# A change to a kernel

A Trainium2 kernel in raw Bass. Each change is traced through the code before it is run; then its result is given, and at the end why.

## The inputs

From the reference program:

~~~python
kernel_name = 'mk_recurrent_d1_jaxref_r8_bcf1b4'
_drawn_inputs = setup_inputs
def setup_inputs(seed: int=0):
    np.random.seed(seed)
    _w = jnp.asarray
    def _L0_attn_setup():
        import jax, jax.numpy as jnp
        import numpy as np
        import math
        B, T, D = (4, 512, 128)
        H, DK, DV, C = (8, 128, 128, 64)
        def _rms_norm(x, eps=1e-06):
            return x * jax.lax.rsqrt(jnp.mean(x * x, axis=-1, keepdims=True) + eps)
        key = jax.random.key(seed)
        ks = jax.random.split(key, 7)
        s = 0.02
        return {'x': jax.random.normal(ks[0], (B, T, D), jnp.float32), 'Wq': jax.random.normal(ks[1], (H * DK, D), jnp.float32) * s, 'Wk': jax.random.normal(ks[2], (H * DK, D), jnp.float32) * s, 'Wv': jax.random.normal(ks[3], (H * DV, D), jnp.float32) * s, 'Wg': jax.random.normal(ks[4], (H, D), jnp.float32) * s, 'bg': jnp.full((H,), 3.0, jnp.float32), 'Wo': jax.random.normal(ks[5], (D, H * DV), jnp.float32) * s, 'qk_gain': jnp.asarray(4.0, jnp.float32)}
    _L0_attn_in = _L0_attn_setup()
    def _L0_ffn_setup():
        import jax, jax.numpy as jnp
        import numpy as np
        DIM = 128
        def _reference_tuple_inner(x, W_r, W_k, W_v, mu_r, mu_k):
            B, T, C = x.shape
            x_prev = jnp.concatenate([jnp.zeros((B, 1, C), x.dtype), x[:, :-1, :]], axis=1)
            xr = mu_r * x + (1.0 - mu_r) * x_prev
            xk = mu_k * x + (1.0 - mu_k) * x_prev
            r = jax.nn.sigmoid(jnp.einsum('btc,dc->btd', xr, W_r))
            k = jnp.einsum('btc,dc->btd', xk, W_k)
            k_act = jnp.square(jax.nn.relu(k))
            out = r * jnp.einsum('btc,dc->btd', k_act, W_v)
            new_state = x[:, -1, :]
            return (out, new_state)
        key = jax.random.key(seed)
        ks = jax.random.split(key, 6)
        B, T, C = (8, 256, DIM)
        x = jax.random.normal(ks[0], (B, T, C), dtype=jnp.float32)
        s = 1.0 / np.sqrt(C)
        W_r = jax.random.uniform(ks[1], (C, C), jnp.float32, -s, s)
        W_k = jax.random.uniform(ks[2], (C, C), jnp.float32, -s, s)
        W_v = jax.random.uniform(ks[3], (C, C), jnp.float32, -s, s)
        mu_r = jax.random.uniform(ks[4], (C,), jnp.float32)
        mu_k = jax.random.uniform(ks[5], (C,), jnp.float32)
        return {'x': x, 'W_r': W_r, 'W_k': W_k, 'W_v': W_v, 'mu_r': mu_r, 'mu_k': mu_k}
    _L0_ffn_in = _L0_ffn_setup()
    _d = {'L0_attn_x': _L0_attn_in['x'], 'L0_attn_Wq': _L0_attn_in['Wq'], 'L0_attn_Wk': _L0_attn_in['Wk'], 'L0_attn_Wv': _L0_attn_in['Wv'], 'L0_attn_Wg': _L0_attn_in['Wg'], 'L0_attn_bg': _L0_attn_in['bg'], 'L0_attn_Wo': _L0_attn_in['Wo'], 'L0_attn_qk_gain': _L0_attn_in['qk_gain'], 'L0_ffn_W_r': _L0_ffn_in['W_r'], 'L0_ffn_W_k': _L0_ffn_in['W_k'], 'L0_ffn_W_v': _L0_ffn_in['W_v'], 'L0_ffn_mu_r': _L0_ffn_in['mu_r'], 'L0_ffn_mu_k': _L0_ffn_in['mu_k']}
    _x0 = _d['L0_attn_x']
    _d['L0_attn_x'] = jax.random.normal(jax.random.fold_in(jax.random.key(seed), 1), (16, 512, 128), dtype=_x0.dtype)
    del _x0
    return _d
def setup_inputs(seed=0):
    import zlib
    import numpy as np
    out = dict(_drawn_inputs(seed))
    spreads = {'L0_attn_bg': (3.0, 0.6)}
    factors = {'L0_attn_Wg': 42.917}
    for name, (base, spread) in spreads.items():
        noise = np.random.default_rng([zlib.crc32(name.encode()), seed]).standard_normal(out[name].shape)
        drawn = base * np.exp(spread * noise) if base else spread * noise
        out[name] = jnp.asarray(drawn.astype(out[name].dtype))
    for name, factor in factors.items():
        out[name] = (out[name] * factor).astype(out[name].dtype)
    return out
~~~

## The kernel

This version passes the check below. Parts that the changes do not touch are left out, as marked.

~~~python
from contextlib import ExitStack
import numpy as np
import concourse.bass as bass
from concourse import mybir
F32 = mybir.dt.float32
F32R = mybir.dt.float32r
BF16 = mybir.dt.bfloat16
ALU = mybir.AluOpType
ACT = mybir.ActivationFunctionType
AX = mybir.AxisListType
P = 128
CH = 64
BANK = 512
# ... lines 14 to 16 left out
def build(nc, x, Wq, Wk, Wv, Wg, bg, Wo, gain, Wr, Wkf, Wvf, mu_r, mu_k, out):
    NSEQ, T, D = x.shape
    H = Wg.shape[0]
    DK = Wq.shape[0] // H
    NT = T // P
    HW = H * D
    HB = BANK // D
    assert D == P and DK == P and T == BANK and H == 2 * HB and NT == 4 and NSEQ % 2 == 0
    SCALE = 1.0 / float(np.sqrt(DK))
    NR = 2 * H
    with ExitStack() as ctx:
# ... lines 28 to 31 left out
        def bank(name, n=1):
            return ctx.enter_context(nc.psum_tensor(name, [P, n * BANK], F32))
        def sem(name):
            return ctx.enter_context(nc.semaphore(name))
        wqk_in = sb("wqk_in", [P, 2 * H, D])
        wq_in, wk_in = wqk_in[:, 0:H, :], wqk_in[:, H:2 * H, :]
        wv_in = sb("wv_in", [P, H, D])
        wo_in = sb("wo_in", [P, HW])
        wg_in = sb("wg_in", [H, D])
        ffn_in = sb("ffn_in", [P, 3, D])
# ... lines 42 to 52 left out
        woT = sb("woT", [P, H, D])
        small_wT = sb("small_wT", [P, 3 * D + H])
        w_hi = sb("w_hi", [P, 3 * HW], F32R)
        w_lo = sb("w_lo", [P, 3 * HW], F32R)
        a_hi = sb("a_hi", [P, HW], F32R)
        a_lo = sb("a_lo", [P, HW], F32R)
        xs = pair("xs", [P, NT, D])
# ... lines 60 to 63 left out
        xn = pair("xn", [P, NT, D])
        xT = pair("xT", [P, 1 + T])
        xT_hi = pair("xT_hi", [P, T], F32R)
# ... lines 67 to 78 left out
        gT = pair("gT", [P, T])
# ... lines 80 to 83 left out
        decay = pair("decay", [P, 2, NT, H])
        q_decay = pair("q_decay", [P, NT, H, 2])
        sgT = sb("sgT", [P, T])
        y = sb("y", [P, NT, D])
# ... lines 88 to 94 left out
        partsT = pair("partsT", [P, P], BF16)
        vp = pair("vp", [P, HW])
# ... lines 97 to 107 left out
        state = sb("state", [P, H, D])
        PJ = [bank("PJ0"), bank("PJ1")]
        SC = bank("SC", 2)
        BK = [bank("BK0"), bank("BK1")]
        OUT = bank("OUT")
        MI = bank("MI")
        SCh = SC[:, :].rearrange("p (h s) -> p h s", h=H)
        MI16 = MI[:, :].bitcast(BF16)
# ... lines 116 to 142 left out
        decay_ready = sem("decay_ready")
# ... lines 144 to 157 left out
        gT_ready = sem("gT_ready")
        proj_filled = sem("proj_filled")
        proj_read = sem("proj_read")
# ... lines 161 to 165 left out
        partsT_filled = sem("partsT_filled")
        partsT_ready = sem("partsT_ready")
# ... lines 168 to 183 left out
        attT_filled = sem("attT_filled")
        attT_ready = sem("attT_ready")
        cross_done = sem("cross_done")
        av_done = sem("av_done")
        incr_filled = sem("incr_filled")
        state_ready = sem("state_ready")
        sg_ready = sem("sg_ready")
        outT_filled = sem("outT_filled")
        y_ready = sem("y_ready")
        block = ctx.enter_context(nc.Block())
        def need(eng, s, n):
# ... lines 195 to 211 stand in the diff
            with eng.Fori(1, NSEQ // 2 - 1) as i:
                run(i * 2, 0, False)
                run(i * 2 + 1, 1, False)
            run(NSEQ - 2, 0, False)
            run(NSEQ - 1, 1, True)
        SPLIT_JOBS = (0, 1, 2, 3, 7, 8, 9, 10)
        def split_dst(n, hi):
            cols = {0: 0, 1: BANK, 2: HW, 3: HW + BANK, 9: 2 * HW, 10: 2 * HW + BANK}
            if n in cols:
                t, c = (w_hi if hi else w_lo), cols[n]
            else:
                t, c = (a_hi if hi else a_lo), (n - 7) * BANK
            return t[:, c:c + BANK]
        @block.sync
        def _(sp):
# ... lines 227 to 232 left out
            for n, w in enumerate((Wr, Wkf, Wvf)):
# ... lines 234 to 239 left out
            def run(s, par, last):
                known = isinstance(s, int)
                if not (known and s + 2 >= NSEQ):
# ... lines 243 to 251 left out
            sp.wait_ge(y_ready, NSEQ)
            sp.dma_start(out[NSEQ - 1].rearrange("(j p) d -> p j d", p=P), y[:, :, :]).then_inc(y_out, 16)
            sp.wait_ge(y_out, 16 * NSEQ)
        NWEIGHTS = 16 * 12
        @block.tensor
        def _(pe):
# ... lines 258 to 260 left out
            for n in range(11):
                need(pe, setup_read, n - 1)
                pb = PJ[n % 2]
                if n < 4:
                    w = (wq_in, wk_in)[n // 2]
                    for i in range(HB):
                        last = pe.transpose(pb[:, i * D:(i + 1) * D], w[:, (n % 2) * HB + i, :], ident[:, :])
                elif n < 6:
                    for i in range(HB):
                        h = (n - 4) * HB + i
                        last = pe.transpose(pb[:, i * D:(i + 1) * D], wo_in[:, h * D:(h + 1) * D], ident[:, :])
                elif n == 6:
                    for i in range(3):
                        pe.transpose(pb[:, i * D:(i + 1) * D], ffn_in[:, i, :], ident[:, :])
                    last = pe.transpose(pb[:, 3 * D:3 * D + H], wg_in[:, :], ident[0:H, 0:H])
                elif n < 9:
                    for i in range(HB):
                        h = (n - 7) * HB + i
                        last = pe.matmul(pb[:, i * D:(i + 1) * D], wq_in[:, h, :], wk_in[:, h, :],
                                         start=True, stop=True)
                else:
                    for i in range(HB):
                        h = (n - 9) * HB + i
                        last = pe.matmul(pb[:, i * D:(i + 1) * D], wv_in[:, h, :], woT[:, h, :],
# ... lines 285 to 291 left out
            def z_stage(s, par):
                pe.wait_ge(xhi_ready, s + 1)
                for j in range(NT):
                    last = pe.matmul(MI[:, j * H:(j + 1) * H], xT[par][:, 1 + j * P:1 + (j + 1) * P],
                                     small_wT[:, 3 * D:3 * D + H], start=True, stop=True)
# ... lines 297 to 303 left out
            def r_stage(s):
                pe.wait_ge(decay_ready, s + 1)
                pe.wait_ge(xrk_ready, s + 1)
                pe.matmul(MI[:, :], small_wT[:, 0:D], xr[:, :], start=True, stop=True).then_inc(r_filled, 1)
            def k_stage(s):
                pe.wait_ge(rexp_ready, s + 1)
                pe.matmul(MI[:, :], small_wT[:, D:2 * D], xk[:, :], start=True, stop=True).then_inc(k_filled, 1)
            def v_stage(s):
                pe.wait_ge(kact_ready, s + 1)
                pe.wait_ge(partsT_ready, s * NT + 2)
                pe.matmul(MI[:, :], small_wT[:, 2 * D:3 * D], k_act[:, :], start=True, stop=True)\
                    .then_inc(v_filled, 1)
            def product(n, pb, hi_lo_pairs):
                need(pe, proj_read, n - 1)
                for i, (lhsT, rhs) in enumerate(hi_lo_pairs):
                    last = pe.matmul(pb[:, :], lhsT, rhs, start=(i == 0), stop=(i == len(hi_lo_pairs) - 1))
                last.then_inc(proj_filled, 1)
            def p_stage(s, par, hs, first_job):
                pe.wait_ge(xlo_ready, s + 1)
                for i, h in enumerate(hs):
                    cols = slice(h * D, (h + 1) * D)
                    product(first_job + i, PJ[h % 2], [(a_hi[:, cols], xT_hi[par][:, :]), (a_hi[:, cols], xT_lo[par][:, :]),
# ... lines 326 to 334 stand in the diff
                    last = pe.matmul(dst[:, i * P:(i + 1) * P], pick[:, j0 + i, :], partsT[b % 2][:, :],
                                     start=True, stop=True)
                return last
            def turn(b, g):
                pe.wait_ge(att_a_ready, g + 1)
                pe.wait_ge(att_b_ready, g + 1)
                for half in range(2):
                    for h in range(half * HB, (half + 1) * HB):
                        last = pe.transpose(SC[:, h * P:(h + 1) * P], att[b][:, h, :], ident[:, :])
# ... lines 344 to 350 stand in the diff
                    if h % HB == 0:
                        pe.wait_ge(attT_ready, g * 2 + 1 + h // HB)
                    last = pe.matmul(OUT[:, j * P:(j + 1) * P], vp[j % 2][:, h * D:(h + 1) * D],
                                     attT[j % 2][:, h, :], start=(j == 0 and h == 0), stop=(h == H - 1))
                last.then_inc(av_done, 1)
            def finish(s):
                pe.wait_ge(sg_ready, s + 1)
                for j in range(NT):
                    last = pe.transpose(OUT[:, j * P:(j + 1) * P], sgT[:, j * P:(j + 1) * P], ident[:, :])
                last.then_inc(outT_filled, 1)
            pe.wait_ge(setup_read, 11)
            xT_stage(0, 0)
            z_stage(0, 0)
            gate_stage(0)
# ... lines 365 to 371 stand in the diff
                    nxt = not (last_s and j == NT - 1)
                    np_, nj = (par, j + 1) if j < NT - 1 else (1 - par, 0)
                    if nxt:
                        if j == NT - 1:
                            pe.wait_ge(xlo_ready, s + 2)
                        project(np_, nj, job(s, j, 0), (0,))
                    pe.wait_ge(parts_ready, g + 1)
                    if j == 0:
                        pe.wait_ge(krelu_ready, s + 1)
                        need(pe, partsT_ready, g)
                    elif j == 2:
                        if last_s:
                            pe.wait_ge(ffn_ready, s + 1)
                        else:
                            pe.wait_ge(xhi_ready, s + 2)
                    elif j == 3 and not last_s:
                        pe.wait_ge(decay_ready, s + 2)
                    else:
# ... lines 390 to 402 stand in the diff
                    elif not (isinstance(s, int) and s == 0):
                        attend(s - 1, 1 - par, NT - 1)
                    for half in range(2):
                        spread(SC[:, half * BANK:(half + 1) * BANK], H + half * HB, j).then_inc(krms_filled, 1)
# ... lines 407 to 420 stand in the diff
                                  mask[:, :, :].rearrange("p h s -> p (h s)"), start=True, stop=False)
                    for half in range(2):
                        pe.wait_ge(pq_ready, g * 2 + half + 1)
                        for h in range(half * HB, (half + 1) * HB):
                            last = pe.matmul(SC[:, h * P:(h + 1) * P], p_q[j % 2][:, h, :],
                                             xT[par][:, 1 + j * P:1 + (j + 1) * P], start=False,
                                             stop=(h % HB == HB - 1))
# ... lines 428 to 433 stand in the diff
                                pe.wait_ge(pdec_ready, s * 6 + 2 * (j - 1) + h // HB + 1)
                            last = pe.matmul(OUT[:, j * P:(j + 1) * P], state[:, h, :], p_dec[:, h, :],
                                             start=(h == 0), stop=False)
                        last.then_inc(cross_done, 1)
                    if j == 3 and not last_s:
                        k_stage(s + 1)
                    if j < NT - 1:
                        for half in range(2):
                            pe.wait_ge(vscaled_ready, s * 6 + 2 * j + half + 1)
                            pe.matmul(BK[half][:, :], xn[par][:, j, :],
# ... lines 444 to 458 stand in the diff
            finish(NSEQ - 1)
        @block.scalar
        def _(act):
            for n in SPLIT_JOBS:
                act.wait_ge(setup_filled, n + 1)
                act.activation(split_dst(n, True), PJ[n % 2][:, :], ACT.Copy).then_inc(setup_hi, 1)
            def norm_stage(s):
                act.wait_ge(var_ready, s + 1)
                act.activation(ln_var[:, :], mean_var[:, :, 1], ACT.Ln, bias=eps[:, 0:1]).then_inc(lnvar_done, 1)
                act.wait_ge(lnvar_done, s + 1)
                act.activation(rstd[:, :], ln_var[:, :], ACT.Exp, scale=-0.5).then_inc(rstd_ready, 1)
            def xT_stage(s, par):
                act.wait_ge(xT_filled, s + 1)
                act.activation(xT[par][:, 1:1 + T], MI[:, :], ACT.Copy).then_inc(xT_ready, 1)
                act.activation(xT_hi[par][:, :], MI[:, :], ACT.Copy).then_inc(xhi_ready, 1)
            def mix_stage(s, par):
                act.wait_ge(xT_ready, s + 1)
                act.wait_ge(small_ready, 2)
                need(act, xrk_ready, s)
                act.activation(mix_r[:, :], xT[par][:, 0:T], ACT.Copy, scale=one_minus_mu[:, 0:1]).then_inc(mix_ready, 1)
                act.activation(mix_k[:, :], xT[par][:, 0:T], ACT.Copy, scale=one_minus_mu[:, 1:2]).then_inc(mix_ready, 1)
# ... lines 480 to 484 left out
            def decay_stage(s, par):
# ... lines 486 to 488 left out
                act.activation(decay[par][:, :, :, :].rearrange("p k j h -> p (k j h)"), MI[:, n:3 * n], ACT.Exp)\
                    .then_inc(decay_ready, 1)
            def r_stage(s):
                act.wait_ge(r_filled, s + 1)
                need(act, rone_done, s)
                act.activation(r_exp[:, :], MI[:, :], ACT.Exp, scale=-1.0).then_inc(rexp_ready, 1)
# ... lines 495 to 503 left out
            def p_stage(s, par, hs, first_job):
                for i, h in enumerate(hs):
                    act.wait_ge(proj_filled, first_job + i + 1)
                    act.activation(p_raw[par][:, h, :], PJ[h % 2][:, :], ACT.Copy).then_inc(proj_read, 1)
            def squares(b, first_job, k):
                act.wait_ge(proj_filled, first_job + k + 1)
                for i in range(HB):
                    last = act.activation(squared[:, k * HB + i, :], PJ[k % 2][:, i * D:(i + 1) * D], ACT.Square,
                                          accum_out=ssq[b][:, k * HB + i:k * HB + i + 1])
                last.then_inc(proj_read, 1)
            def rms_stage(b, first_job, count):
                act.wait_ge(proj_read, first_job + 4)
                act.activation(ln_ms[:, :], ssq[b][:, :], ACT.Ln, bias=eps[:, 1:2], scale=1.0 / DK)\
                    .then_inc(lnms_done, 1)
                act.wait_ge(lnms_done, count)
# ... lines 519 to 527 stand in the diff
            norm_stage(0)
            xT_stage(0, 0)
            mix_stage(0, 0)
            gate_log_stage(0)
            decay_stage(0, 0)
            r_stage(0)
# ... lines 534 to 542 stand in the diff
                    act.activation(attT[b][:, half * HB:(half + 1) * HB, :],
                                   SCh[:, half * HB:(half + 1) * HB, :], ACT.Copy).then_inc(attT_ready, 1)
            def run(s, par, last_s):
                for j in range(NT):
                    g = s * NT + j
                    nxt = not (last_s and j == NT - 1)
                    nb = (j + 1) % 2
                    if nxt:
                        squares(nb, job(s, j, 0), 0)
                    if not (isinstance(s, int) and s == 0 and j == 0):
                        attT_stage(nb, g - 1)
                    if nxt:
                        squares(nb, job(s, j, 0), 1)
                    for half in range(2):
                        act.wait_ge(krms_filled, g * 2 + half + 1)
                        act.activation(k_rms[j % 2][:, half * BANK:(half + 1) * BANK],
                                       SC[:, half * BANK:(half + 1) * BANK], ACT.Copy).then_inc(krms_ready, 1)
                    if nxt:
                        squares(nb, job(s, j, 0), 2)
                    if j == 0 and not last_s:
                        norm_stage(s + 1)
                    if j == 2 and not last_s:
                        mix_stage(s + 1, 1 - par)
                    if j == 3 and not last_s:
                        r_stage(s + 1)
                    if nxt:
# ... lines 569 to 591 stand in the diff
        def _(dve):
            dve.memset(eps[:, 0:1], LN_EPS)
            dve.memset(eps[:, 1:2], RMS_EPS).then_inc(small_ready, 1)
            dve.memset(parts[:, :], 0.0)
            for b in range(2):
                dve.memset(xT[b][:, 0:1], 0.0)
                dve.memset(att[b][:, :, :], 0.0)
                dve.memset(q_decay[b][:, :, :, 0], 1.0)
            dve.memset(span[:, :, :], 0.0).then_inc(zeroed, 1)
            dve.wait_ge(zeroed, 1)
            dve.memset(span[0:CH, 0, :], 1.0)
# ... lines 603 to 605 left out
            dve.tensor_scalar(one_minus_mu[:, :], mu[:, :], -1.0, 1.0, ALU.mult, ALU.add).then_inc(small_ready, 1)
# ... lines 607 to 616 left out
            def norm_stage(s, par):
                dve.wait_ge(var_ready, s + 1)
                dve.wait_ge(rstd_ready, s + 1)
                for j in range(NT):
                    last = dve.tensor_scalar(xn[par][:, j, :], xs[par][:, j, :], mean_var[:, j, 0:1],
                                             rstd[:, j:j + 1], ALU.subtract, ALU.mult)
                last.then_inc(xn_ready, 1)
            def xlo_stage(s, par):
                dve.wait_ge(xhi_ready, s + 1)
                dve.tensor_tensor(xT_lo[par][:, :], xT[par][:, 1:1 + T], xT_hi[par][:, :].bitcast(F32),
                                  ALU.subtract).then_inc(xlo_ready, 1)
            def mix_stage(s, par):
                dve.wait_ge(mix_ready, s * 2 + 2)
                need(dve, k_filled, s)
                dve.scalar_tensor_tensor(xr[:, :], xT[par][:, 1:1 + T], mu[:, 0:1], mix_r[:, :], ALU.mult, ALU.add)
                dve.scalar_tensor_tensor(xk[:, :], xT[par][:, 1:1 + T], mu[:, 1:2], mix_k[:, :], ALU.mult, ALU.add)\
                    .then_inc(xrk_ready, 1)
            def z_stage(s):
                dve.wait_ge(z_filled, s + 1)
                dve.tensor_tensor(zb[:, :, :], MI[:, 0:NT * H].rearrange("p (j h) -> p j h", j=NT),
                                  bg_all[:, :].rearrange("p (o h) -> p o h", o=1).broadcast_to([P, NT, H]), ALU.add)\
                    .then_inc(zb_done, 1)
                dve.wait_ge(zb_done, s + 1)
                dve.scalar_tensor_tensor(z_neg[:, :, :], zb[:, :, :], -1.0, zb[:, :, :], ALU.mult, ALU.min)\
# ... lines 641 to 646 left out
            def r_stage(s, half):
                if half == 0:
                    dve.wait_ge(rexp_ready, s + 1)
                    need(dve, ffn_ready, s)
                    dve.tensor_scalar(r_sig[:, :], r_exp[:, :], 1.0, None, ALU.add).then_inc(rone_done, 1)
                    dve.wait_ge(rone_done, s + 1)
                t = slice(half * HALF, (half + 1) * HALF)
                dve.reciprocal(r_sig[:, t], r_sig[:, t]).then_inc(rsig_done, 1)
            def v_stage(s):
                dve.wait_ge(v_filled, s + 1)
                dve.wait_ge(rsig_done, s * 2 + 2)
                dve.tensor_tensor(ffn[:, :], MI[:, :], r_sig[:, :], ALU.mult).then_inc(ffn_ready, 1)
            def f_stage(s, half):
                if half == 0:
                    dve.wait_ge(fexp_ready, s + 1)
                    dve.tensor_scalar(f_exp[:, :], f_exp[:, :], 1.0, None, ALU.add).then_inc(fone_done, 1)
# ... lines 663 to 665 left out
            def silu_stage(s, par):
                dve.wait_ge(fsig_done, s * 2 + 2)
                dve.tensor_tensor(gT[par][:, :], ffn[:, :], f_exp[:, :], ALU.mult).then_inc(gT_ready, 1)
            def split_factors(step, b, count):
                if step == 0:
                    dve.wait_ge(rms_ready, count)
                    dve.tensor_scalar(rms[b][:, 0:H], rms[b][:, 0:H], gain_all[:, 0:1], None, ALU.mult)\
                        .then_inc(gained, 1)
                elif step == 1:
                    dve.wait_ge(gained, count)
                    need(dve, partsT_filled, count - 1)
                    dve.tensor_copy(parts[:, 0:NR], rms[b][:, :]).then_inc(split_step, 1)
                elif step == 2:
                    dve.wait_ge(split_step, count * 4 - 3)
                    dve.tensor_tensor(res1[:, :], rms[b][:, :], parts[:, 0:NR], ALU.subtract).then_inc(split_step, 1)
                elif step == 3:
                    dve.wait_ge(split_step, count * 4 - 2)
                    dve.tensor_copy(parts[:, NR:2 * NR], res1[:, :]).then_inc(split_step, 1)
                elif step == 4:
                    dve.wait_ge(split_step, count * 4 - 1)
                    dve.tensor_tensor(res2[:, :], res1[:, :], parts[:, NR:2 * NR], ALU.subtract)\
                        .then_inc(split_step, 1)
# ... lines 688 to 693 stand in the diff
                dve.wait_ge(setup_filled, n + 1)
                if n in SPLIT_JOBS:
                    dve.wait_ge(setup_hi, SPLIT_JOBS.index(n) + 1)
                    last = dve.tensor_tensor(split_dst(n, False), PJ[n % 2][:, :], split_dst(n, True).bitcast(F32),
                                             ALU.subtract)
                elif n < 6:
                    last = dve.tensor_copy(woT[:, (n - 4) * HB:(n - 3) * HB, :].rearrange("p h d -> p (h d)"),
                                           PJ[n % 2][:, :])
                else:
                    last = dve.tensor_copy(small_wT[:, :], PJ[n % 2][:, 0:3 * D + H])
                last.then_inc(setup_read, 1)
            norm_stage(0, 0)
            xlo_stage(0, 0)
            z_stage(0)
            gate_stage(0)
            mix_stage(0, 0)
# ... lines 710 to 735 stand in the diff
                        r_stage(s, 1)
                    if j == 1:
                        if not last_s:
                            norm_stage(s + 1, 1 - par)
                        v_stage(s)
                    if j == 2:
                        if not last_s:
                            xlo_stage(s + 1, 1 - par)
# ... lines 744 to 811 stand in the diff
                return v[:, :].rearrange("p (h o) -> p h o", o=1).broadcast_to([P, H, CH])
            sequences(dve, run)
            dve.wait_ge(av_done, NSEQ * NT)
            dve.wait_ge(gT_ready, NSEQ)
            dve.tensor_tensor(sgT[:, :], OUT[:, :], gT[1][:, :], ALU.mult).then_inc(sg_ready, 1)
            dve.wait_ge(outT_filled, NSEQ)
            dve.wait_ge(residual_in, 16 * NSEQ)
            dve.tensor_tensor(y_flat, OUT[:, :], y_flat, ALU.add).then_inc(y_ready, 1)
        @block.gpsimd
        def _(pool):
            pool.memset(ident[:, :], 0.0)
# ... lines 823 to 838 left out
                    .then_inc(pick_ready, 1)
            def run(s, par, last_s):
                for j in range(NT):
                    g = s * NT + j
                    b = j % 2
                    if j == 0:
                        pool.wait_ge(decay_ready, s + 1)
                    need(pool, att_b_ready, g)
                    if j < NT - 1:
                        pool.wait_ge(rms_ready, g + 1)
                        need(pool, incr_filled, s * 6 + 2 * j)
# ... lines 850 to 856 stand in the diff
                            pool.tensor_tensor(
                                v_scaled[:, cs].rearrange("p (h d) -> p h d", h=HB),
                                vp[b][:, cs].rearrange("p (h d) -> p h d", h=HB),
                                v_scale[:, hs].rearrange("p (h o) -> p h o", o=1).broadcast_to([P, HB, D]),
                                ALU.mult).then_inc(vscaled_ready, 1)
                    if j > 0:
                        need(pool, cross_done, s * 3 + j - 1)
                        for half in range(2):
                            pool.wait_ge(pq_ready, g * 2 + half + 1)
                            hs = slice(half * HB, (half + 1) * HB)
                            pool.tensor_tensor(
# ... lines 868 to 870 left out
                                .broadcast_to([P, 2 * HB, CH]), ALU.mult).then_inc(pdec_ready, 1)
# ... lines 872 to 876 left out
                    pool.tensor_tensor(att[b][CH:P, :, CH:P], own[b][CH:P, :, :],
                                       inv_total[b][CH:P, :].rearrange("p (h o) -> p h o", o=1)
                                       .broadcast_to([CH, H, CH]), ALU.mult).then_inc(att_b_ready, 1)
# ... lines 880 to 898 left out
~~~

## The check

Each version is built for the chip and then run in the instruction-level simulator with its race detector on. The run must end, and the outputs must be finite and agree with the reference within bounds. A version can fail by a data race, a semaphore race, a deadlock, NaN or inf, wrong values, a read of memory that it has not written, or a refusal by the build. The simulator fills memory that was never written with NaN and refuses most reads of bytes that still belong to an earlier tile.

## Change 1, to the kernel above

~~~diff
--- before.py
+++ after.py
@@ -195,17 +195,19 @@
             if not (isinstance(n, int) and n <= 0):
                 eng.wait_ge(s, n)
         def job(s, j, k):
-            return 2 * HB + 6 + s * 32 + (0, 6, 12, 22)[j] + k
-        def tile_job(s, j, k):
+            return H + 6 + s * 32 + (0, 6, 12, 22)[j] + k
+        def v_at(s, j):
+            return 4 if j < 2 or (isinstance(s, int) and s == NSEQ - 1) else 6
+        def p_at(i):
+            return (4, 5, 8, 9)[i]
+        def v_jobs(s, j):
             if j > 0:
-                return job(s, j - 1, k)
+                return job(s, j - 1, v_at(s, j - 1)) + 2
             if isinstance(s, int) and s == 0:
-                return 2 * HB + k
-            return job(s - 1, NT - 1, k)
-        def p_job(s, h):
-            if isinstance(s, int) and s == 0:
-                return h
-            return job(s - 1, 2 + h // HB, 6 + h % HB)
+                return H + 6
+            return job(s - 1, NT - 1, v_at(s - 1, NT - 1)) + 2
+        def p_heads(j, i):
+            return range((j - 2) * HB + i, (j - 2) * HB + i + 2)
         def sequences(eng, run):
             run(0, 0, False)
             run(1, 1, False)
@@ -326,9 +328,9 @@
                                             (a_lo[:, cols], xT_hi[par][:, :])])
             def project(par, j, first_job, ks):
                 t = slice(j * P, (j + 1) * P)
-                for k in ks:
+                for i, k in enumerate(ks):
                     cols = slice(k * BANK, (k + 1) * BANK)
-                    product(first_job + k, PJ[k % 2], [(xT_hi[par][:, t], w_hi[:, cols]), (xT_hi[par][:, t], w_lo[:, cols]),
+                    product(first_job + i, PJ[k % 2], [(xT_hi[par][:, t], w_hi[:, cols]), (xT_hi[par][:, t], w_lo[:, cols]),
                                             (xT_lo[par][:, t], w_hi[:, cols])])
             def spread(dst, j0, b):
                 for i in range(HB):
@@ -344,7 +346,7 @@
                     last.then_inc(attT_filled, 1)
             def attend(s, par, j):
                 g = s * NT + j
-                pe.wait_ge(proj_read, tile_job(s, j, 5) + 1)
+                pe.wait_ge(proj_read, v_jobs(s, j))
                 if j == 0:
                     need(pe, y_ready, s)
                 for h in range(H):
@@ -365,7 +367,7 @@
             r_stage(0)
             k_stage(0)
             p_stage(0, 0, range(H), 0)
-            project(0, 0, 2 * HB, range(6))
+            project(0, 0, H, range(6))
             def run(s, par, last_s):
                 for j in range(NT):
                     g = s * NT + j
@@ -390,13 +392,13 @@
                         pe.wait_ge(partsT_ready, g)
                     pe.transpose(MI16[:, 0:P], parts[:, :], ident16[:, :]).then_inc(partsT_filled, 1)
                     if nxt:
-                        project(np_, nj, job(s, j, 0), (1,))
+                        project(np_, nj, job(s, j, 1), (1,))
                     if not (isinstance(s, int) and s == 0 and j == 0):
                         turn((j + 1) % 2, g - 1)
                     pe.wait_ge(partsT_ready, g + 1)
-                    if j > 0:
-                        pe.wait_ge(state_ready, s * 6 + 2 * j)
                     for half in range(2):
+                        if j > 0:
+                            pe.wait_ge(state_ready, s * 6 + 2 * j - 1 + half)
                         spread(BK[half][:, :], half * HB, j).then_inc(qrms_filled, 1)
                     if j > 0:
                         attend(s, par, j - 1)
@@ -407,14 +409,14 @@
                     if j == 1:
                         v_stage(s)
                     if nxt:
-                        project(np_, nj, job(s, j, 0), (2,))
+                        project(np_, nj, job(s, j, 2), (2,))
                     if j == 2 and not last_s:
                         z_stage(s + 1, 1 - par)
                     if j == 3 and not last_s:
                         pe.wait_ge(partsT_ready, g + 1)
                         r_stage(s + 1)
                     if nxt:
-                        project(np_, nj, job(s, j, 0), (3,))
+                        project(np_, nj, job(s, j, 3), (3,))
                     for half in range(2):
                         pe.wait_ge(krms_ready, g * 2 + half + 1)
                         pe.matmul(SC[:, half * BANK:(half + 1) * BANK], ident16[:, :],
@@ -428,6 +430,8 @@
                         last.then_inc(scores_filled, 1)
                     if j == 0 and not (isinstance(s, int) and s == 0):
                         finish(s - 1)
+                    if j >= 2 and not last_s:
+                        p_stage(s + 1, 1 - par, p_heads(j, 0), job(s, j, p_at(0)))
                     if j > 0:
                         for h in range(H):
                             if h % HB == 0:
@@ -444,15 +448,14 @@
                                       v_scaled[:, half * BANK:(half + 1) * BANK], start=True, stop=True)\
                                 .then_inc(incr_filled, 1)
                     if nxt:
-                        project(np_, nj, job(s, j, 0), (4, 5))
+                        project(np_, nj, job(s, j, v_at(s, j)), (4, 5))
                     if j == 1 and not last_s:
                         pe.wait_ge(ffn_ready, s + 1)
                         xT_stage(s + 1, 1 - par)
                     if j == 2 and not last_s:
                         gate_stage(s + 1)
-                        p_stage(s + 1, 1 - par, range(HB), job(s, j, 6))
-                    if j == 3 and not last_s:
-                        p_stage(s + 1, 1 - par, range(HB, H), job(s, j, 6))
+                    if j >= 2 and not last_s:
+                        p_stage(s + 1, 1 - par, p_heads(j, 2), job(s, j, p_at(2)))
             sequences(pe, run)
             turn(1, NSEQ * NT - 1)
             attend(NSEQ - 1, 1, NT - 1)
@@ -519,9 +522,9 @@
                 act.activation(rms[b][:, :], ln_ms[:, :], ACT.Exp, scale=-0.5).then_inc(rms_ready, 1)
             def v_stage(b, first_job, tiles_done):
                 need(act, av_done, tiles_done)
-                for k in (4, 5):
-                    act.wait_ge(proj_filled, first_job + k + 1)
-                    act.activation(vp[b][:, (k - 4) * BANK:(k - 3) * BANK], PJ[k % 2][:, :], ACT.Copy)\
+                for i in range(2):
+                    act.wait_ge(proj_filled, first_job + i + 1)
+                    act.activation(vp[b][:, i * BANK:(i + 1) * BANK], PJ[i][:, :], ACT.Copy)\
                         .then_inc(proj_read, 1)
             act.preload_act_table_set("natural_log_exp_and_others")
             act.wait_ge(small_ready, 2)
@@ -534,9 +537,9 @@
             k_stage(0)
             p_stage(0, 0, range(H), 0)
             for k in range(4):
-                squares(0, 2 * HB, k)
-            rms_stage(0, 2 * HB, 1)
-            v_stage(0, 2 * HB, 0)
+                squares(0, H, k)
+            rms_stage(0, H, 1)
+            v_stage(0, H + 4, 0)
             def attT_stage(b, g):
                 for half in range(2):
                     act.wait_ge(attT_filled, g * 2 + half + 1)
@@ -569,23 +572,25 @@
                         squares(nb, job(s, j, 0), 3)
                     if j == 2 and not last_s:
                         gate_log_stage(s + 1)
+                    if nxt:
+                        rms_stage(nb, job(s, j, 0), g + 2)
+                    if j >= 2 and not last_s:
+                        p_stage(s + 1, 1 - par, p_heads(j, 0), job(s, j, p_at(0)))
                     if j == 3 and not last_s:
                         k_stage(s + 1)
-                    if nxt:
-                        rms_stage(nb, job(s, j, 0), g + 2)
-                        v_stage(nb, job(s, j, 0), g)
                     act.wait_ge(shifted_ready, g + 1)
                     act.activation(own[j % 2][:, :, :], own[j % 2][:, :, :], ACT.Exp, scale=SCALE)\
                         .then_inc(exp_ready, 1)
+                    if nxt:
+                        v_stage(nb, job(s, j, v_at(s, j)), g)
                     if j == 1 and not last_s:
                         xT_stage(s + 1, 1 - par)
                     if j == 1:
                         f_stage(s)
                     if j == 2 and not last_s:
                         decay_stage(s + 1, 1 - par)
-                        p_stage(s + 1, 1 - par, range(HB), job(s, j, 6))
-                    if j == 3 and not last_s:
-                        p_stage(s + 1, 1 - par, range(HB, H), job(s, j, 6))
+                    if j >= 2 and not last_s:
+                        p_stage(s + 1, 1 - par, p_heads(j, 2), job(s, j, p_at(2)))
             sequences(act, run)
             attT_stage(1, NSEQ * NT - 1)
         @block.vector
@@ -688,6 +693,25 @@
                 else:
                     dve.wait_ge(split_step, count * 4)
                     dve.tensor_copy(parts[:, 2 * NR:3 * NR], res2[:, :]).then_inc(parts_ready, 1)
+            def partsT_stage(b, count):
+                dve.wait_ge(partsT_filled, count)
+                dve.tensor_copy(partsT[b][:, :], MI16[:, 0:P]).then_inc(partsT_ready, 1)
+            def state_update(s, par, j, half):
+                if half == 0:
+                    dve.wait_ge(decay_ready, s + 1)
+                    if j > 0:
+                        dve.wait_ge(state_ready, s * 6 + 2 * j)
+                dve.wait_ge(incr_filled, s * 6 + 2 * j + half + 1)
+                if j == 0:
+                    last = dve.tensor_copy(state[:, half * HB:(half + 1) * HB, :].rearrange("p h d -> p (h d)"),
+                                           BK[half][:, :])
+                else:
+                    for i in range(HB):
+                        h = half * HB + i
+                        last = dve.scalar_tensor_tensor(
+                            state[:, h, :], state[:, h, :], decay[par][:, 0, j, h:h + 1],
+                            BK[half][:, i * D:(i + 1) * D], ALU.mult, ALU.add)
+                last.then_inc(state_ready, 1)
             y_flat = y[:, :, :].rearrange("p j d -> p (j d)")
             norm_stats(0, 0, 16)
             for n in range(11):
@@ -710,26 +734,25 @@
             for step in range(6):
                 split_factors(step, 0, 1)
             r_stage(0, 0)
+            partsT_stage(0, 1)
             def run(s, par, last_s):
                 first = isinstance(s, int) and s == 0
                 for j in range(NT):
                     g = s * NT + j
                     b = j % 2
                     nxt = not (last_s and j == NT - 1)
-                    dve.wait_ge(partsT_filled, g + 1)
-                    dve.tensor_copy(partsT[b][:, :], MI16[:, 0:P]).then_inc(partsT_ready, 1)
-                    if j == 0 and not first:
-                        dve.wait_ge(av_done, g)
-                        dve.wait_ge(gT_ready, s)
-                        dve.tensor_tensor(sgT[:, :], OUT[:, :], gT[1 - par][:, :], ALU.mult).then_inc(sg_ready, 1)
                     if j == 0:
-                        dve.wait_ge(proj_read, p_job(s, H - 1) + 1)
+                        dve.wait_ge(proj_read, H if first else job(s - 1, NT - 1, p_at(3)) + 1)
                     for half in range(2):
                         dve.wait_ge(qrms_filled, g * 2 + half + 1)
                         hs = slice(half * HB, (half + 1) * HB)
                         dve.tensor_tensor(p_q[b][:, hs, :], p_raw[par][:, hs, j * P:(j + 1) * P],
                                           BK[half][:, :].rearrange("p (h t) -> p h t", h=HB), ALU.mult)\
                             .then_inc(pq_ready, 1)
+                    if j == 0 and not first:
+                        dve.wait_ge(av_done, g)
+                        dve.wait_ge(gT_ready, s)
+                        dve.tensor_tensor(sgT[:, :], OUT[:, :], gT[1 - par][:, :], ALU.mult).then_inc(sg_ready, 1)
                     if j == 0:
                         if not last_s:
                             norm_stats(s + 1, 1 - par, x_loads(s, par))
@@ -744,68 +767,57 @@
                             z_stage(s + 1)
                         f_stage(s, 0)
                     if j == 3:
+                        if not last_s:
+                            mix_stage(s + 1, 1 - par)
                         f_stage(s, 1)
                     dve.wait_ge(krms_ready, g * 2 + 2)
                     dve.wait_ge(scores_filled, g * 2 + 2)
                     kr = k_rms[b][:, :].rearrange("p (h s) -> p h s", h=H)
+                    if nxt:
+                        split_factors(0, (j + 1) % 2, g + 2)
                     dve.tensor_tensor(own[b][0:CH, :, :], SCh[0:CH, :, 0:CH], kr[0:CH, :, 0:CH], ALU.mult)
+                    if nxt:
+                        split_factors(1, (j + 1) % 2, g + 2)
                     dve.tensor_tensor(own[b][CH:P, :, :], SCh[CH:P, :, CH:P], kr[CH:P, :, CH:P], ALU.mult)\
                         .then_inc(own_ready, 1)
                     if nxt:
-                        split_factors(0, (j + 1) % 2, g + 2)
+                        split_factors(2, (j + 1) % 2, g + 2)
                     dve.wait_ge(own_ready, g + 1)
                     dve.tensor_reduce(top[:, :], own[b][:, :, :], AX.X, ALU.max).then_inc(top_done, 1)
                     if nxt:
-                        split_factors(1, (j + 1) % 2, g + 2)
+                        split_factors(3, (j + 1) % 2, g + 2)
                     dve.wait_ge(top_done, g + 1)
                     dve.tensor_tensor(own[b][:, :, :], own[b][:, :, :], over(top), ALU.subtract)\
                         .then_inc(shifted_ready, 1)
                     if nxt:
-                        split_factors(2, (j + 1) % 2, g + 2)
+                        split_factors(4, (j + 1) % 2, g + 2)
                     dve.tensor_tensor(att[b][CH:P, :, 0:CH], SCh[CH:P, :, 0:CH], kr[CH:P, :, 0:CH], ALU.mult)
                     if j == 2 and not last_s:
                         gate_stage(s + 1)
                     if nxt:
-                        split_factors(3, (j + 1) % 2, g + 2)
+                        split_factors(5, (j + 1) % 2, g + 2)
                     dve.wait_ge(exp_ready, g + 1)
                     dve.tensor_reduce(total[:, :], own[b][:, :, :], AX.X, ALU.add).then_inc(total_done, 1)
-                    if nxt:
-                        split_factors(4, (j + 1) % 2, g + 2)
                     dve.wait_ge(total_done, g + 1)
                     dve.reciprocal(inv_total[b][:, :], total[:, :]).then_inc(inv_ready, 1)
-                    if nxt:
-                        split_factors(5, (j + 1) % 2, g + 2)
                     dve.wait_ge(inv_ready, g + 1)
                     dve.tensor_tensor(att[b][0:CH, :, 0:CH], own[b][0:CH, :, :], over(inv_total[b])[0:CH, :, :],
                                       ALU.mult).then_inc(att_a_ready, 1)
-                    if j == 2 and not last_s:
-                        mix_stage(s + 1, 1 - par)
-                    if j == 3:
-                        silu_stage(s, par)
-                        if not last_s:
-                            r_stage(s + 1, 0)
+                    if j < NT - 1:
+                        state_update(s, par, j, 0)
+                    if nxt:
+                        partsT_stage((j + 1) % 2, g + 2)
+                    if j < NT - 1:
+                        state_update(s, par, j, 1)
                     if j == 0 and not first:
                         dve.wait_ge(outT_filled, s)
                         dve.wait_ge(residual_in, s * 16)
                         dve.tensor_tensor(y_flat, OUT[:, :], y_flat, ALU.add)\
                             .then_inc(y_ready, 1)
-                    if j < NT - 1:
-                        dve.wait_ge(decay_ready, s + 1)
-                        for half in range(2):
-                            dve.wait_ge(incr_filled, s * 6 + 2 * j + half + 1)
-                            if j == 0:
-                                last = dve.tensor_copy(
-                                    state[:, half * HB:(half + 1) * HB, :].rearrange("p h d -> p (h d)"),
-                                    BK[half][:, :])
-                            else:
-                                if half == 0:
-                                    dve.wait_ge(state_ready, s * 6 + 2 * j)
-                                for i in range(HB):
-                                    h = half * HB + i
-                                    last = dve.scalar_tensor_tensor(
-                                        state[:, h, :], state[:, h, :], decay[par][:, 0, j, h:h + 1],
-                                        BK[half][:, i * D:(i + 1) * D], ALU.mult, ALU.add)
-                            last.then_inc(state_ready, 1)
+                    if j == 3:
+                        silu_stage(s, par)
+                        if not last_s:
+                            r_stage(s + 1, 0)
             def x_loads(s, par):
                 return s * 8 + (16 if par == 0 else 24)
             def over(v):
@@ -850,7 +862,7 @@
                         pool.tensor_tensor(v_scale[:, :], rms[b][:, H:NR], decay[par][:, 1, j, :], ALU.mult)\
                             .then_inc(vscale_done, 1)
                         pool.wait_ge(vscale_done, s * 3 + j + 1)
-                        pool.wait_ge(proj_read, tile_job(s, j, 5) + 1)
+                        pool.wait_ge(proj_read, v_jobs(s, j))
                         for half in range(2):
                             hs = slice(half * HB, (half + 1) * HB)
                             cs = slice(half * BANK, (half + 1) * BANK)
~~~

### Trace

1. The hunks in order.
- Helpers: `job` writes `H` for `2 * HB`. `v_at`, `p_at`, `v_jobs` and `p_heads` replace `tile_job` and `p_job`.
- PE `project`: numbered by position in `ks`, on PJ0/PJ1.
- PE `attend`: waits `proj_read` by `v_jobs`.
- PE spread: `state_ready` waited per half before BK0 and BK1.
- PE `p_stage`: two heads before cross and two after V, in tiles 2 and 3.
- ACT: the same split; `rms_stage` earlier, `v_stage` after the exp, with `PJ[i]`.
- DVE: `partsT_stage` at the end of the previous tile, `state_update` in halves around it. `sgT` after p_q, mix in tile 3, split steps earlier, y and silu/r later.
- Pool: waits `v_jobs`.

2. Job numbers. H=8, so job(0,0,0)=14, with tiles at +0, +6, +12, +22 and 32 per sequence. PE order in tile 2: k0..k3 are jobs 26..29, heads 0,1 are 30,31 (`p_at`=4,5), V is 32,33 (`v_at`=6), heads 2,3 are 34,35. Tile 3 takes 36..45 with heads 4..7, and the next sequence starts at 46 = 14+32. The count closes. `project(np_, nj, job(s, j, 1), (1,))` gives job+0, and `project(0, 0, H, range(6))` gives 8..13.

3. Does every job n share its bank with n-2, as `need(pe, proj_read, n - 1)` assumes? Banks in tile 2 run 0,1,0,1, then h%2=0,1, V 0,1, h=2,3 as 0,1. All tile bases are even, so bank equals n%2. ACT reads squares 0..3, `p_stage` at 4,5, `v_stage` at 6,7 from `PJ[i]`, then p at 8,9: the same order as the fills, so a `proj_read` count names exact jobs.

4. Last sequence, tile 2: `v_at`=4 and no p jobs, so V is at 4,5. `attend(NSEQ-1, ., 3)` uses job(NSEQ-1,2,4)+2, which matches. With a register s, `isinstance` is false and 6 is used, right because the Fori covers sequences 2..NSEQ-3. v_jobs(0,0)=14 is the count after jobs 8..13. The DVE wait for p_raw is 8 at s=0 and otherwise job(s-1,3,9)+1, past head 7.

5. p_raw and operands. The earlier PE `p_stage(s+1)` in tile 2 needs `xlo_ready` s+2, which it waits for. DVE runs `xlo_stage(s + 1, 1 - par)` before its krms/scores waits, so no cycle. Could ACT overwrite p_raw[1-par] while s-1 still reads it? Its fill comes from PE in tile 2 of s, long after PE passed the `pq_ready` and `pdec_ready` waits of s-1.

6. BK reuse. Tile j-1 raises `state_ready` to s*6+2j-1 after BK0 and to s*6+2j after BK1. The PE wait `s * 6 + 2 * j - 1 + half` gives exactly these. For j=1, s=0: 1 then 2. Cross in tile j reads all of `state` after the second wait. `state_update` overwrites state only after `incr_filled` of tile j, issued behind cross on PE; matmuls complete in program order. For its own RAW, half 0 waits `state_ready` s*6+2j. DVE on BK1 beside PE on BK0 is two banks.

7. `partsT_stage` moved ahead: is there a deadlock? In tile j DVE waits `partsT_filled` g+2, raised by PE in tile j+1 before any `state_ready` wait. Among what precedes it on PE:
- `parts_ready` g+2: split step 5 comes earlier on DVE.
- `proj_read` for the first job: ACT finishes V and p after `shifted_ready`, earlier on DVE.
- next tile 0: `krelu_ready` s+2, from ACT `k_stage` in tile 3, before its exp.
- next tile 2: `xhi_ready` s+2, whose transposes wait `ffn_ready` and norm output, both earlier in DVE tile 1. On the last sequence it is `ffn_ready`.
- next tile 3: `decay_ready` s+2, fed by DVE `gate_stage(s+1)`, issued before split step 5.
- next tile 1: `partsT_ready` g+1, already raised.
Then DVE does state half 1, which PE's second spread needs. No cycle. Across the Fori edge each engine prints its own loop and absolute counts, with no shared barrier in the lines.

8. MI bank. PE writes nothing else to MI between the transpose and `pe.wait_ge(partsT_ready, g + 1)`: only PJ projections and SC turns. z, v and r come later. The ACT reads of MI (`krelu`, xT, decay) are what the waits before the transpose cover, so DVE and ACT do not meet there. partsT[(j+1)%2] was last read by tile g-1 spreads, behind PE at g+1.

9. Split steps. Step 0 now waits `rms_ready` g+2 before `own`. ACT `rms_stage` follows squares, `norm_stage`, `r_stage` and `gate_log_stage`. These need var stats, mix and z from DVE, all issued before the krms wait. ACT needs nothing from `own` there. Step 1 waits `gained`; step 2 waits 4c-3, step 5 waits 4c: counts match four increments. The WAR on `parts` keeps `need(dve, partsT_filled, count - 1)`.

10. Mix in tile 3. PE `r_stage(s+1)` waits `xrk_ready` s+2; DVE reaches mix after p_q, whose `qrms_filled` comes before PE's r. `mix_ready` comes from ACT tile 2. The last readers of xr/xk are covered by `k_filled`.

11. Tile 0 output. DVE p_q waits `qrms_filled`, which PE raises before `attend(s-1,3)`; then sgT waits `av_done`, PE `finish` waits `sg_ready`. The y add now follows state half 1. PE `attend(s,0)` needs `y_ready` s only in tile 1 after the spreads, so the y add is not behind it. Silu after `partsT_stage` still precedes the next sgT, guarded by `gT_ready`. `f_exp` is rewritten by ACT in tile 1; the waits of that `f_stage` are left out.

12. ACT order. In tile 3 ACT does p(0), then `k_stage`; PE does p(0), cross, `k_stage`. Cross waits `pdec_ready` from Pool, which needs pq and earlier tiles only. `v_stage` after exp writes vp[nb] with `av_done` ≥ g, raised in PE tile g before the V fill. Where tile g-1 has an incr, Pool's read of that vp ended before it, and PE issues it ahead of its tile g fills. rms[nb] has the same cover.

13. Weighing. No operand changes engine or memory, and no new tensor appears. The riskiest new access is PE's spread into BK0 before DVE has finished BK1, closed by `pe.wait_ge(state_ready, s * 6 + 2 * j - 1 + half)`. The riskiest order is DVE waiting on the next tile's transpose, closed in step 7. The sync engine's loads and some stage waits are not printed, which leaves some doubt. The forecast is a pass.

Verdict before the run: it passes the check (chance of passing: 88 in 100).

### Result

The version passed the check.

## Why change 1 passed

A near version deadlocked:

~~~text
DeadlockException: Deadlock detected!
simulate(): machine quiescent with 36 timeline(s) still parked — deadlock:
  core 0 I-137: parked on SemWait { wait: SyncWait { sync_type: semaphore, id: 177, ant_name: Some("y_ready"), wait_mode: sem_ge_imm, wait_value: Some(16), wait_reg: None }, receive_overhead_ns: 0 }
  core 0 I-2941: parked on SemWait { wait: SyncWait { sync_type: semaphore, id: 145, ant_name: Some("proj_read"), wait_mode: sem_ge_imm, wait_value: Some(511), wait_reg: None }, receive_overhead_ns: 29 }
[cut]
~~~

From that version to this one:

~~~diff
--- before.py
+++ after.py
@@ -197,14 +197,14 @@
         def job(s, j, k):
             return H + 6 + s * 32 + (0, 6, 12, 22)[j] + k
-        def v_at(j):
-            return 4 if j < 2 else 6
+        def v_at(s, j):
+            return 4 if j < 2 or (isinstance(s, int) and s == NSEQ - 1) else 6
         def p_at(i):
             return (4, 5, 8, 9)[i]
         def v_jobs(s, j):
             if j > 0:
-                return job(s, j - 1, v_at(j - 1)) + 2
+                return job(s, j - 1, v_at(s, j - 1)) + 2
             if isinstance(s, int) and s == 0:
                 return H + 6
-            return job(s - 1, NT - 1, v_at(NT - 1)) + 2
+            return job(s - 1, NT - 1, v_at(s - 1, NT - 1)) + 2
         def p_heads(j, i):
             return range((j - 2) * HB + i, (j - 2) * HB + i + 2)
@@ -449,5 +449,5 @@
                                 .then_inc(incr_filled, 1)
                     if nxt:
-                        project(np_, nj, job(s, j, v_at(j)), (4, 5))
+                        project(np_, nj, job(s, j, v_at(s, j)), (4, 5))
                     if j == 1 and not last_s:
                         pe.wait_ge(ffn_ready, s + 1)
@@ -583,5 +583,5 @@
                         .then_inc(exp_ready, 1)
                     if nxt:
-                        v_stage(nb, job(s, j, v_at(j)), g)
+                        v_stage(nb, job(s, j, v_at(s, j)), g)
                     if j == 1 and not last_s:
                         xT_stage(s + 1, 1 - par)
~~~

The easiest break is the last sequence, where tile 2 runs no head jobs, so V must follow k0..k3 directly. With NSEQ = 16, `job(15, 2, 0)` is 14 + 480 + 12 = 506. The four k jobs are 506..509, and `proj_read` stands at 510 once ACT has read them.

The near version's `v_at(j)` gives 6 for j = 2. The first V product is then numbered 512, and `need(pe, proj_read, n - 1)` asks for 511. Only 510 increments exist, because the next would come from reading that V product. I-2941 is parked on `proj_read` at 511, which matches this count. I-137, parked on `y_ready` at 16, fits the sync engine's `sp.wait_ge(y_ready, NSEQ)` and is likely only downstream.

The passing version adds `(isinstance(s, int) and s == NSEQ - 1)`, so V is 510 and 511 and waits 509 and 510. ACT uses the same function, and `v_jobs(15, 3)` becomes 510 + 2 = 512, the final count. Earlier sequences keep 6, since `p_heads` jobs occupy 4 and 5 there. The last `run` receives the Python integer `NSEQ - 1`, so the test takes effect; the Fori trips cover sequences 2..13.

The deciding rule comes from the code: a `wait_ge` on a semaphore raised by 1 each time, such as `proj_read`, needs as many increments as its value. The message confirms it.

The trace in hindsight. The forecast was right. Step 4 decided it: "`v_at`=4 and no p jobs, so V is at 4,5", the exact place where the near version hung, though it gave no absolute counts; these are 510 and 511. Steps 2 and 3 support it with numbering and bank parity that recount correctly. Step 7 depends partly on the `krelu_ready` increment in ACT's `k_stage`, whose lines are left out, and step 11 leaves the `f_stage` waits open. The sync loads were an open doubt too. The pass settles these for the simulator's check of this build; it does not settle the chip, which was not run.

To carry over. When jobs are renumbered around an optional group, count the semaphore for the sequence that skips the group and compare the total with each wait on every engine that uses the numbering.
